# A change to a kernel

A Trainium2 kernel in raw Bass for eight cores. Each change is traced through the code before it is run; then its result is given, and at the end why.

## The inputs

The reference program's inputs, by name, type and shape, before any split over the cores:

~~~text
L0_attn_x: float32 [1, 8192, 2048]
L0_attn_Wq: float32 [2048, 2048]
L0_attn_Wk: float32 [512, 2048]
L0_attn_Wv: float32 [512, 2048]
L0_attn_Wo: float32 [2048, 2048]
L0_ffn_W_router: float32 [2048, 8]
L0_ffn_W_gate: float32 [2048, 5504]
L0_ffn_W_up: float32 [2048, 5504]
L0_ffn_W_down: float32 [5504, 2048]
L0_ffn_sA_gate: float32 [2048, 8]
L0_ffn_sB_gate: float32 [8, 5504]
L0_ffn_sA_up: float32 [2048, 8]
L0_ffn_sB_up: float32 [8, 5504]
L0_ffn_sA_down: float32 [5504, 8]
L0_ffn_sB_down: float32 [8, 2048]
L0_ffn_A_gate: float32 [8, 2048, 8]
L0_ffn_B_gate: float32 [8, 8, 5504]
L0_ffn_A_up: float32 [8, 2048, 8]
L0_ffn_B_up: float32 [8, 8, 5504]
L0_ffn_A_down: float32 [8, 5504, 8]
L0_ffn_B_down: float32 [8, 8, 2048]
L0_ffn_expert_bias: float32 [8]
~~~

## The kernel

This version passes the check below. Parts that the changes do not touch are left out, as marked.

~~~python
import math
import numpy as np
import ml_dtypes
from contextlib import ExitStack
import concourse.bass as bass
import concourse.mybir as mybir
from concourse.bass_utils import run_bass_kernel_spmd
F32 = mybir.dt.float32
BF16 = mybir.dt.bfloat16
AF = mybir.ActivationFunctionType
ALU = mybir.AluOpType
AX = mybir.AxisListType
BF = ml_dtypes.bfloat16
D = 2048
NT = 8192
NCORE = 8
TPC = NT // NCORE
NMY = TPC // 128
NALL = NT // 128
NH = 16
NKV = 4
HD = 128
KV = 512
DFF = 5504
NDFF = DFF // 128
T0 = 8
T1 = T0 + TPC // 128
NCB = D // 128
NG = NALL // 2
NU = 2 * NH
NQ = 4
NCH = 11
C_EPS_LN = 0
C_EPS_RMS = 1
C_QBIAS = 2
C_VNEPS = 4
RMS_EPS = float(np.finfo(np.float32).eps)
class Tally:
    def __init__(self):
        self.n = 0
    def up(self):
        self.n += 1
        return 1
def build():
    nc = bass.Bass("TRN2", target_bir_lowering=False, dynamic_dma_scratch_size=8192)
    x_my = nc.dram_tensor("x_my", [NT, D], F32, kind="ExternalInput").ap()
    wq_r = nc.dram_tensor("wq_r", [NH, 128, D], F32, kind="ExternalInput").ap()
    wk_r = nc.dram_tensor("wk_r", [NKV, 128, D], F32, kind="ExternalInput").ap()
    wvT = nc.dram_tensor("wvT", [D, KV], F32, kind="ExternalInput").ap()
    woT = nc.dram_tensor("woT", [D, D], F32, kind="ExternalInput").ap()
    wg_r = nc.dram_tensor("wg_r", [NDFF, 128, D], F32, kind="ExternalInput").ap()
    wu_r = nc.dram_tensor("wu_r", [NDFF, 128, D], F32, kind="ExternalInput").ap()
    wd = nc.dram_tensor("wd", [DFF, D], F32, kind="ExternalInput").ap()
    rup = nc.dram_tensor("rup", [D, 152], F32, kind="ExternalInput").ap()
    vbg = nc.dram_tensor("vbg", [72, DFF], F32, kind="ExternalInput").ap()
    vbu = nc.dram_tensor("vbu", [72, DFF], F32, kind="ExternalInput").ap()
    udn = nc.dram_tensor("udn", [DFF, 72], F32, kind="ExternalInput").ap()
    vbd = nc.dram_tensor("vbd", [72, D], F32, kind="ExternalInput").ap()
    ebias = nc.dram_tensor("ebias", [128, 8], F32, kind="ExternalInput").ap()
    eye = nc.dram_tensor("eye", [128, 128], BF16, kind="ExternalInput").ap()
    out = nc.dram_tensor("out", [TPC, D], F32, kind="ExternalOutput").ap()
    qtd = nc.dram_tensor("qtd", [128, NH * TPC], BF16, kind="Internal").ap()
    vnd = nc.dram_tensor("vnd", [128, NKV * TPC], BF16, kind="Internal").ap()
    dnd = [nc.dram_tensor(f"dnd{i}", [4, 512], F32, kind="Internal").ap() for i in range(2)]
    rdd = [nc.dram_tensor(f"rdd{i}", [1, 512], F32, kind="Internal").ap() for i in range(2)]
    ctx = ExitStack()
    def ps(st, name, shape, dt):
        return st.enter_context(nc.psum_tensor(name, shape, dt))
    def sem(name):
        return ctx.enter_context(nc.semaphore(name))
    def at(off, name, shape, dt):
        return nc.alloc_sbuf_tensor_at(name, shape, dt, offset=off)
    CONST0 = 8320
    R0 = CONST0 + 1792
# ... lines 75 to 82 left out
    nshift = at(CONST0 + 1344, "nshift", [128, 8], F32)
# ... lines 84 to 87 left out
    ln3 = [at(CONST0 + 1696 + 32 * i, f"ln3_{i}", [128, 8], F32) for i in range(2)]
# ... lines 89 to 99 left out
    KVp = KV_sb[:, :].rearrange("p (k w) -> p k w", k=2 * NKV)
    xown = lambda cb: KVp[:, cb // 4, 3072 + (cb % 4) * TPC: 3072 + (cb % 4 + 1) * TPC]
    wqb = lambda h: KVp[:, 4 + h % 8 // 2, 3072 + 2048 * (h % 2):3072 + 2048 * (h % 2 + 1)]
    xs = [at(KV0 + 16384 * (4 + i) + 6144, f"xs{i}", [128, D], F32) for i in range(2)]
    xbuf = lambda t: xs[t - 2] if t in (2, 3) else xa[t % 2]
    vnh = lambda t: KVp[:, t - T0, 2048:2560]
    vnT_own = KVp[:, :, 2560:3072]
    YT_sb = at(R0, "YT_sb", [128, NH * TPC], BF16)
    qth = [at(R0 + 32768 + 2048 * i, f"qth{i}", [128, TPC], BF16) for i in range(2)]
    vnT_sb = at(R0 + 36864, "vnT_sb", [128, NKV * TPC], BF16)
    P_sb = [at(R0 + 45056 + 3072 * i, f"P_sb{i}", [128, 1536], BF16) for i in range(8)]
    pacc_sb = at(R0 + 69632, "pacc_sb", [128, 1536], F32)
    phl_sb = at(R0 + 75776, "phl_sb", [128, 1024], BF16)
    yraw_sb = at(R0 + 77824, "yraw_sb", [128, 512], F32)
    dnc_sb = at(R0 + 79872, "dnc_sb", [128, 512], F32)
    rdn_sb = at(R0 + 81920, "rdn_sb", [128, 512], F32)
    dv_sb = at(R0 + 83968, "dv_sb", [128, 512], F32)
    yv_sb = at(R0 + 86016, "yv_sb", [128, 512], BF16)
    dred_sb = at(R0 + 87040, "dred_sb", [128, 16], F32)
    rc_sb = at(R0 + 87104, "rc_sb", [128, 8], F32)
    wo_sb = at(KV0, "wo_sb", [128, NCB * D], BF16)
    xa2 = [at(UP0 + 8192 * i, f"xa2_{i}", [128, D], F32) for i in range(2)]
    xn2b = at(UP0 + 16384, "xn2b", [128, D], BF16)
    xn2T = at(TOP0, "xn2T", [128, NCB * TPC], BF16)
    L0 = R0 + 32768
    vbg_sb = at(L0, "vbg_sb", [72, DFF], BF16)
    vbu_sb = at(L0 + 11008, "vbu_sb", [72, DFF], BF16)
    vbd_sb = at(L0 + 22016, "vbd_sb", [72, D], BF16)
    t2s_sb = at(L0 + 26112, "t2s_sb", [72, TPC], BF16)
    udn_sb = at(L0 + 28160, "udn_sb", [128, NDFF * 72], BF16)
    rup_sb = at(L0 + 34368, "rup_sb", [128, NCB * 152], BF16)
    tgu_sb = at(L0 + 39232, "tgu_sb", [72, 3 * TPC], BF16)
    tgu = [at(L0 + 45376 + 448 * i, f"tgu{i}", [128, 216], BF16) for i in range(2)]
    GAP0 = UP0 + 22528
    SM0 = GAP0 + 8192
    bst3 = at(SM0, "bst3", [128, NMY * 24], F32)
    r_ex = [at(SM0 + 768 + 224 * i, f"r_ex{i}", [128, 8], F32) for i in range(2)]
    r_sc = [at(SM0 + 800 + 224 * i, f"r_sc{i}", [128, 8], F32) for i in range(2)]
    r_bi = [at(SM0 + 832 + 224 * i, f"r_bi{i}", [128, 8], F32) for i in range(2)]
    r_mx = [at(SM0 + 864 + 224 * i, f"r_mx{i}", [128, 8], F32) for i in range(2)]
    r_sum = [at(SM0 + 896 + 224 * i, f"r_sum{i}", [128, 8], F32) for i in range(2)]
    r_w9 = [at(SM0 + 928 + 224 * i, f"r_w9{i}", [128, 16], F32) for i in range(2)]
    hid = at(KV0, "hid", [128, NDFF * TPC], BF16)
    WGU = [GAP0, R0, R0 + 8192, R0 + 16384]
    wg_sb = [at(a, f"wg_sb{i}", [128, D], BF16) for i, a in enumerate(WGU)]
    wu_sb = [at(a + 4096, f"wu_sb{i}", [128, D], BF16) for i, a in enumerate(WGU)]
    WDQ = [R0 + 24576, R0 + 28672] + [R0 + 4096 * i for i in range(6)] + [L0 + 4096 * i for i in range(5)]
    wdq_sb = [at(a, f"wdq_sb{i}", [128, 4 * 512], BF16) for i, a in enumerate(WDQ)]
    ffn_sb = xn2T
    x2r = [at(a, f"x2r{i}", [128, D], F32) for i, a in enumerate((L0 + 28160, L0 + 36352, GAP0))]
    aC = ExitStack()
    tp_ps = [ps(aC, f"tp_ps{i}", [128, 1024], BF16) for i in range(2)]
    kq_ps = [ps(aC, f"kq_ps{i}", [128, 512], F32) for i in range(3)]
    ssq_ps = ps(aC, "ssq_ps", [128, 512], F32)
    vnT_ps = ssq_ps[:, 0:256].bitcast(BF16)
    v_ps = [ps(aC, f"v_ps{i}", [128, KV], F32) for i in range(2)]
    aC.close()
    bC = ExitStack()
    S_ps = [ps(bC, f"S_ps{i}", [128, 1536], F32) for i in range(2)]
    yT_ps = ps(bC, "yT_ps", [128, 512], F32)
    dn_ps = ps(bC, "dn_ps", [128, 512], F32)
    bC.close()
    cw = ExitStack()
    cps = [ps(cw, f"cps{i}", [128, 512], F32) for i in range(6)]
    ctp = ps(cw, "ctp", [128, 1024], BF16)
    rps = ps(cw, "rps", [128, 152], F32)
    tgT_ps = ctp[0:72, 0:384]
    cw.close()
    d1P = ExitStack()
# ... lines 169 to 174 left out
    opb = [ps(d2P, f"opb{i}", [128, 512], F32) for i in range(NMY)]
    ops = [opb[i] for i in (6, 7, 2, 3, 0, 1, 4, 5)]
    eye_in, ebias_in, consts_set = sem("eye_in"), sem("ebias_in"), sem("consts_set")
    x_in = [sem(f"x_in{i}") for i in range(4)]
# ... lines 179 to 190 left out
    pv_done, y_done, yraw_done = sem("pv_done"), sem("y_done"), sem("yraw_done")
    pacc_done, phl_done, dnc_done, yv_done = sem("pacc_done"), sem("phl_done"), sem("dnc_done"), sem("yv_done")
    dnd_out, dred_in, rc_done, rdd_out, rdn_in = sem("dnd_out"), sem("dred_in"), sem("rc_done"), sem("rdd_out"), sem("rdn_in")
    dot_done, dot_read, corr_done = sem("dot_done"), sem("dot_read"), sem("corr_done")
    xr_in = [sem("xr_in0"), sem("xr_in1")]
    wo_in, wo_done = sem("wo_in"), sem("wo_done")
    c_var, c_rstd, x2c_done, x2_stored = sem("c_var"), sem("c_rstd"), sem("x2c_done"), sem("x2_stored")
    c2_var, c2_neg = sem("c2_var"), sem("c2_neg")
    xn2_done, x2tp_done, xn2T_done = sem("xn2_done"), sem("x2tp_done"), sem("xn2T_done")
    rup_in, lora_in = sem("rup_in"), sem("lora_in")
    r_mm, lex_done, tgu_done = sem("r_mm"), sem("lex_done"), sem("tgu_done")
    tgT_mm, tgT_done = sem("tgT_mm"), sem("tgT_done")
    wgu_in = [sem(f"wgu_in{i}") for i in range(4)]
    gu_done, silu_done, hid_done, t2_done = sem("gu_done"), sem("silu_done"), sem("hid_done"), sem("t2_done")
    t2s_done = sem("t2s_done")
    wd_in = [sem(f"wd_in{i}") for i in range(13)]
    dch_done, q_done, ffn_done, fst_done = sem("dch_done"), sem("q_done"), sem("ffn_done"), sem("fst_done")
    x2_in = [sem(f"x2_in{i}") for i in range(3)]
    d_var, d_neg, d_rstd, out_done, out_stored = sem("d_var"), sem("d_neg"), sem("d_rstd"), sem("out_done"), sem("out_stored")
    dve_seq = sem("dve_seq")
    act_seq = sem("act_seq")
    SEQ = [(n, nh) for nh in range(2) for n in range(3)] + [(n, nh) for n in range(3, NDFF) for nh in range(2)]
    LAST = {n: max(s for s, k in enumerate(SEQ) if k[0] == n) for n in range(NDFF)}
    NS = len(SEQ)
    NB = NALL // 4
    JOBS = [("k", b, j) for b in range(4) for j in range(NKV)] + [("q", hf, h) for h in range(NH) for hf in range(2)] \
        + [("k", b, j) for b in range(4, NB) for j in range(NKV)]
    JOB = {k: i for i, k in enumerate(JOBS)}
    Q0 = JOB["q", 0, 0]
    USES = []
    for b in range(NB):
        i = JOB["k", b, 0]
        if b == 2:
            USES += [("vn", 8), ("job", i), ("vn", 9), ("job", i + 1), ("vn", 10), ("job", i + 2)]
        elif b == 3:
            USES += [("job", JOB["k", 2, 3]), ("vn", 11), ("vn", 12), ("job", i), ("vn", 13), ("job", i + 1),
                     ("vn", 14), ("job", i + 2), ("job", i + 3)]
            USES += [("job", Q0 + k) for k in range(2 * NH - 1)]
        else:
            if b == 4:
                USES += [("job", i - 1), ("vn", 15)]
            USES += [("job", i + j) for j in range(NKV)]
    FREED = {k: i + 1 for i, k in enumerate(USES)}
    NKT = NU * NALL
    NX = (NKT + 2) // 3
    tiles = lambda X: range(3 * X, min(3 * X + 3, NKT))
    DVE_X, ROUNDS, DOTS = [], {}, {}
    LAST_X = [(NALL * u + NALL - 1) // 3 for u in range(NU)]
    for u in range(NU):
# ... lines 240 to 243 left out
        for lo, hi in ((xa_ - 1, inside[1]), (inside[5], inside[9]), (inside[13], inside[17]), (inside[18], end)):
            after = inside[3] if hi == inside[1] else hi
            ks = [T for X in range(max(lo, 0), hi + 1) if X not in DVE_X[u] for T in tiles(X) if T // NALL == u]
            ROUNDS[after] = (u, ks, hi == inside[1], hi == end)
        if u >= 1:
            DOTS[inside[1]] = u - 1
    NADD = len(DVE_X[0]) - 1
    assert sorted(T for u, ks, a, z in ROUNDS.values() for T in ks) == \
        [T for T in range(NKT) if T // 3 not in DVE_X[T // NALL]]
    ROUND_N = {X: i + 1 for i, X in enumerate(sorted(ROUNDS))}
    UNIT_R = [ROUND_N[LAST_X[u]] for u in range(NU)]
    SUMMED = {T // 3: ROUND_N[X] for X in sorted(ROUNDS) for T in ROUNDS[X][1]}
    ADDED = {X: NADD * u + max(k, 1) for u in range(NU) for k, X in enumerate(DVE_X[u])}
    USED = {X: X + 1 for X in range(NX)}
    Y_N = {u: i + 1 for i, u in enumerate(u for u in range(NU) if u % 3 != 2)}
    cat = lambda ap, c: ap.rearrange("p (c o) -> p c o", c=c)
    rows = lambda ap: ap.rearrange("(c p) o -> p c o", p=128)
    def sync(s):
        for t in range(NALL):
# ... lines 263 to 271 left out
            if t >= 4:
                s.wait_ge(xn_done, t - 1 if t >= 6 else t - 3)
            if t == 4:
                s.wait_ge(wk_in[0], 16)
# ... lines 276 to 297 left out
            s.wait_ge(rc_done, u + 1)
            s.dma_start(out=rdd[u % 2].rearrange("o (p c) -> p (o c)", c=4), in_=rc_sb[:, 4:8]).then_inc(rdd_out, 16)
            s.wait_ge(rdd_out, 16 * (u + 1))
            s.wait_ge(corr_done, u)
            s.dma_start(out=rdn_sb[:, :], in_=rdd[u % 2].broadcast_to([128, 512])).then_inc(rdn_in, 16)
        for t in range(NMY):
            b = t % 2
            s.wait_ge(x2c_done, 4 * (t + 1))
            s.dma_start(out=out[t * 128:(t + 1) * 128, :], in_=xa2[b][:, :]).then_inc(x2_stored, 16)
            if t + 2 < NMY:
                s.wait_ge(x2_stored, 16 * (t + 1))
                s.wait_ge(xn2_done, 2 * (t + 1))
                s.dma_start(out=xa2[b][:, :], in_=x_my[(T0 + t + 2) * 128:(T0 + t + 3) * 128, :]).then_inc(xr_in[b], 16)
        s.wait_ge(x2_stored, 16 * NMY)
        s.wait_ge(t2s_done, 1)
        s.wait_ge(gu_done, NS)
        for q in range(3):
            s.dma_start(out=x2r[q][:, :], in_=out[q * 128:(q + 1) * 128, :]).then_inc(x2_in[q], 16)
        for q in range(NMY):
            for hf in range(2):
                s.wait_ge(out_done, 2 * q + hf + 1)
                s.dma_start(out=out[q * 128:(q + 1) * 128, hf * 1024:(hf + 1) * 1024],
                            in_=x2r[q % 3][:, hf * 1024:(hf + 1) * 1024]).then_inc(out_stored, 16)
            if q + 3 < NMY:
                s.wait_ge(out_stored, 32 * (q + 1))
                s.dma_start(out=x2r[q % 3][:, :], in_=out[(q + 3) * 128:(q + 4) * 128, :]).then_inc(x2_in[q % 3], 16)
        s.wait_ge(out_stored, 32 * NMY)
    def gpsimd(g):
        for c in range(4):
            g.dma_start(out=cat(wv_sb[:, c * 4 * KV:(c + 1) * 4 * KV], 4), in_=rows(wvT)[:, 4 * c:4 * c + 4, :]).then_inc(wv_in[c], 16)
        for j in range(NKV):
            g.dma_start(out=wk_sb[:, j * D:(j + 1) * D], in_=wk_r[j]).then_inc(wk_in[j], 16)
        for h in range(NH):
            if h < 8:
                g.wait_ge(xn_done, 7 + h)
            else:
                g.wait_ge(kq_done, Q0 + 2 * (h - 8) + 2)
            g.dma_start(out=wqb(h), in_=wq_r[h]).then_inc(wq_in[h % 8], 16)
        for cb in range(NCB):
            g.wait_ge(dn_done, UNIT_R[15] + cb)
            g.dma_start(out=wo_sb[:, cb * D:(cb + 1) * D], in_=woT[cb * 128:(cb + 1) * 128, :]).then_inc(wo_in, 16)
        def gate_up(n):
            g.dma_start(out=cat(wg_sb[n % 4][:, :], NCB), in_=rows(wg_r[n])).then_inc(wgu_in[n % 4], 16)
            g.dma_start(out=cat(wu_sb[n % 4][:, :], NCB), in_=rows(wu_r[n])).then_inc(wgu_in[n % 4], 16)
        def down(n):
            j, ch = divmod(n, NCH)
            f0 = ch * 4
            nd = min(4, NDFF - f0)
            g.dma_start(out=cat(wdq_sb[n % 13][:, 0:nd * 512], nd),
                        in_=rows(wd[f0 * 128:(f0 + nd) * 128, j * 512:(j + 1) * 512])).then_inc(wd_in[n % 13], 16)
        g.wait_ge(dn_done, UNIT_R[23])
        gate_up(0)
        g.wait_ge(corr_done, NU)
        g.dma_start(out=cat(rup_sb[:, :], NCB), in_=rows(rup)).then_inc(rup_in, 16)
        g.dma_start(out=vbg_sb[:, :], in_=vbg).then_inc(lora_in, 16)
        g.dma_start(out=vbu_sb[:, :], in_=vbu).then_inc(lora_in, 16)
        g.dma_start(out=cat(udn_sb[:, :], NDFF), in_=rows(udn)).then_inc(lora_in, 16)
        g.dma_start(out=vbd_sb[:, :], in_=vbd).then_inc(lora_in, 16)
        g.wait_ge(wo_done, 4 * NMY)
        for n in range(1, 4):
            gate_up(n)
        for n in range(4, NDFF):
            if n == 8:
                down(0)
                down(1)
            g.wait_ge(gu_done, LAST[n - 4] + 1)
            gate_up(n)
        g.wait_ge(gu_done, NS)
        for n in range(2, 13):
            down(n)
        for n in range(13, NQ * NCH):
            g.wait_ge(dch_done, n - 12)
            down(n)
    def vector(v):
        dv = Tally()
        def x_stats(t):
            if t >= NALL:
                return
            st = lnA[t % 4]
            v.wait_ge(x_in[t % 4], 16 * (t // 4 + 1))
            for k in range(4):
                v.bn_stats(bst1[:, 6 * k:6 * k + 6], xbuf(t)[:, k * 512:(k + 1) * 512]).then_inc(dve_seq, dv.up())
            v.wait_ge(dve_seq, dv.n)
            v.bn_aggr(st[:, 0:2], bst1[:, :]).then_inc(a_var, 1)
            v.wait_ge(a_var, t + 1)
            v.tensor_scalar(st[:, 4:5], st[:, 0:1], -1.0, None, ALU.mult).then_inc(a_neg, 1)
        def xT_out(t):
            if t >= NALL:
                return
            b, k = divmod(t, 4)
            for r in range(2):
                v.wait_ge(xtr_done, 2 * t + r + 1)
                if T0 <= t < T1:
                    v.tensor_copy(KVp[:, 2 * r:2 * r + 2, 3072:7168].rearrange("p k (c q) -> p k c q", c=4)[:, :, :, (t - T0) * 128:(t - T0 + 1) * 128],
                                  tp_ps[r][:, :].rearrange("p (k c q) -> p k c q", k=2, c=4)).then_inc(xnT_done, 1)
                    continue
                if b == 1 or t >= T1 + 4:
                    v.wait_ge(v_done, t - 3)
                    v.wait_ge(kq_done, JOB["k", b - 1, NKV - 1] + 1)
                v.tensor_copy(cat(xnT_sb[:, :], NCB)[:, 8 * r:8 * r + 8, k * 128:(k + 1) * 128],
                              cat(tp_ps[r][:, :], 8)).then_inc(xnT_done, 1)
        def scale(i):
            kind, b, j = JOBS[i]
            v.wait_ge(rr_done, i + 1)
            if kind == "k":
                if b == T1 // 4 + 1:
                    v.wait_ge(vn_stored, 16)
                dst = KVh[:, j, b * 512:(b + 1) * 512]
            else:
                k = i - Q0
                if k >= 2:
                    v.wait_ge(q_stored[k % 2], 16 * (k // 2))
                dst = qst[k % 2][:, :]
            v.tensor_tensor(dst, kq_ps[i % 3][:, :], rr_sb[:, :], ALU.mult).then_inc(ssq_free, 1)
        def vn_scale(t):
            v.wait_ge(vsq_done, t - T0 + 1)
            v.tensor_reduce(rv4[t % 2][:, :], cat(qst[t % 2][:, :], NKV), AX.X, ALU.add).then_inc(vred_done, 1)
            v.wait_ge(rv_done, t - T0 + 1)
            r = rv4[t % 2][:, :].rearrange("p (h o) -> p h o", o=1).broadcast_to([128, NKV, 128])
            v.tensor_tensor(cat(vnh(t), NKV), cat(v_ps[t % 2][:, :], NKV), r, ALU.mult).then_inc(vnh_done, 1)
        def vnT_out(t):
            v.wait_ge(vnt_done, t - T0 + 1)
            dst = vnT_own.rearrange("p (j b) q -> p j b q", b=2)[:, :, (t - T0) // 4, (t % 4) * 128:(t % 4 + 1) * 128]
            v.tensor_copy(dst, cat(vnT_ps, NKV)).then_inc(ssq_free, 1)
        v.memset(consts_sb[:, :], 0.0).then_inc(dve_seq, dv.up())
        v.wait_ge(dve_seq, dv.n)
        v.memset(consts_sb[:, C_EPS_LN:C_EPS_LN + 1], 1e-5)
# ... lines 425 to 497 left out
        def vn_of(u):
            h, qb = divmod(u, 2)
            return vnT_sb[:, (h // NKV) * TPC + qb * 512: (h // NKV) * TPC + (qb + 1) * 512]
        def unit_end(u):
# ... lines 502 to 510 left out
            v.wait_ge(yraw_done, u + 1)
            v.tensor_tensor(yv_sb[:, :], yraw_sb[:, :], vn_of(u), ALU.mult).then_inc(yv_done, 1)
            v.wait_ge(dot_done, u + 1)
            v.tensor_tensor(dv_sb[:, :], dn_ps[:, :], vn_of(u), ALU.mult).then_inc(dot_read, 1)
            v.wait_ge(dot_read, u + 1)
            v.tensor_tensor(yraw_sb[:, :], yraw_sb[:, :], dv_sb[:, :], ALU.subtract).then_inc(dve_seq, dv.up())
        def inverse(u):
            v.wait_ge(dred_in, 16 * (u + 1))
            v.tensor_reduce(rc_sb[:, 0:4], dred_sb[:, :].rearrange("p (r c) -> p c r", r=4), AX.X, ALU.add).then_inc(dve_seq, dv.up())
            v.wait_ge(dve_seq, dv.n)
            v.reciprocal(rc_sb[:, 4:8], rc_sb[:, 0:4]).then_inc(rc_done, 1)
        def divide(u):
            h, qb = divmod(u, 2)
            v.wait_ge(rdn_in, 16 * (u + 1))
            v.wait_ge(dve_seq, dv.n)
            v.tensor_tensor(YT_sb[:, h * TPC + qb * 512: h * TPC + (qb + 1) * 512], yraw_sb[:, :], rdn_sb[:, :],
                            ALU.mult).then_inc(corr_done, 1)
        for u in range(NU):
            if u >= 1:
                unit_end(u - 1)
            for k, X in enumerate(DVE_X[u]):
                v.wait_ge(e_done, X + 1)
                P = P_sb[X % 8]
                if k == 0:
                    P0 = P
                elif k == 1:
                    v.tensor_tensor(pacc_sb[:, :], P0[:, :], P[:, :], ALU.add).then_inc(pacc_done, 1)
                else:
                    v.wait_ge(pacc_done, NADD * u + k - 1)
                    v.tensor_tensor(pacc_sb[:, :], P[:, :], pacc_sb[:, :], ALU.add).then_inc(pacc_done, 1)
                if k == 2 and u >= 1:
                    inverse(u - 1)
# ... lines 543 to 545 left out
            for k in range(1, 3):
                v.tensor_tensor(pacc_sb[:, 0:512], pacc_sb[:, 0:512], pacc_sb[:, k * 512:(k + 1) * 512], ALU.add).then_inc(dve_seq, dv.up())
                v.wait_ge(dve_seq, dv.n)
            v.tensor_copy(phl_sb[:, 0:512], pacc_sb[:, 0:512]).then_inc(dve_seq, dv.up())
            v.wait_ge(dve_seq, dv.n)
            v.tensor_tensor(phl_sb[:, 512:1024], pacc_sb[:, 0:512], phl_sb[:, 0:512], ALU.subtract).then_inc(phl_done, 1)
# ... lines 552 to 554 left out
        def router(t):
# ... lines 556 to 560 left out
            v.wait_ge(lex_done, t + 1)
            v.tensor_scalar(r_sc[b][:, :], r_ex[b][:, :], 1.0, None, ALU.add).then_inc(dve_seq, dv.up())
            v.wait_ge(dve_seq, dv.n)
            v.reciprocal(r_sc[b][:, :], r_sc[b][:, :]).then_inc(dve_seq, dv.up())
            v.wait_ge(dve_seq, dv.n)
            v.tensor_tensor(r_bi[b][:, :], r_sc[b][:, :], ebias_sb[:, :], ALU.add).then_inc(dve_seq, dv.up())
            v.wait_ge(dve_seq, dv.n)
            v.max(r_mx[b][:, :], r_bi[b][:, :]).then_inc(dve_seq, dv.up())
            v.wait_ge(dve_seq, dv.n)
            v.scalar_tensor_tensor(r_bi[b][:, :], r_bi[b][:, :], r_mx[b][:, 1:2], r_sc[b][:, :],
                                   ALU.is_ge, ALU.mult).then_inc(dve_seq, dv.up())
            v.wait_ge(dve_seq, dv.n)
            v.tensor_reduce(r_sum[b][:, 0:1], r_bi[b][:, :], AX.X, ALU.add).then_inc(dve_seq, dv.up())
            v.wait_ge(dve_seq, dv.n)
            v.tensor_scalar(r_sum[b][:, 1:2], r_sum[b][:, 0:1], 1e-8, None, ALU.add).then_inc(dve_seq, dv.up())
            v.wait_ge(dve_seq, dv.n)
            v.reciprocal(r_sum[b][:, 2:3], r_sum[b][:, 1:2]).then_inc(dve_seq, dv.up())
            v.wait_ge(dve_seq, dv.n)
            v.tensor_scalar(r_w9[b][:, 1:9], r_bi[b][:, :], r_sum[b][:, 2:3], 0.125, ALU.mult, ALU.mult).then_inc(dve_seq, dv.up())
            v.wait_ge(dve_seq, dv.n)
            if t >= 2:
                v.wait_ge(tgT_mm, t - 1)
            w9 = r_w9[b][:, 0:9].rearrange("p (u e r) -> p u e r", u=1, r=1)
            v.tensor_tensor(tgu[b][:, 0:144].rearrange("p (u e r) -> p u e r", u=2, r=8),
                            rps[:, 8:152].rearrange("p (u e r) -> p u e r", u=2, r=8),
                            w9.broadcast_to([128, 2, 9, 8]), ALU.mult)
            v.tensor_copy(tgu[b][:, 144:216].rearrange("p (u e r) -> p u e r", u=1, r=8),
                          w9.broadcast_to([128, 1, 9, 8])).then_inc(tgu_done, 1)
        for t in range(NMY):
            b = t % 2
            for oc in range(4):
                v.wait_ge(wo_done, 4 * t + oc + 1)
                v.bn_stats(bst1[:, 6 * oc:6 * oc + 6], cps[(4 * t + oc) % 6][:, :]).then_inc(dve_seq, dv.up())
                if oc == 0 and t >= 2:
                    router(t - 2)
            v.wait_ge(dve_seq, dv.n)
            v.bn_aggr(ln1[b][:, 0:2], bst1[:, :]).then_inc(c_var, 1)
            v.wait_ge(c_rstd, t + 1)
            v.wait_ge(xr_in[b], 16 * (t // 2 + 1))
            def residual(oc):
                x2 = xa2[b][:, oc * 512:(oc + 1) * 512]
                v.scalar_tensor_tensor(x2, cps[(4 * t + oc) % 6][:, :], ln1[b][:, 3:4], x2, ALU.mult, ALU.add).then_inc(x2c_done, 1)
            def stats(oc):
                v.wait_ge(x2c_done, 4 * t + oc + 1)
                v.bn_stats(bst2[:, 6 * oc:6 * oc + 6], xa2[b][:, oc * 512:(oc + 1) * 512]).then_inc(dve_seq, dv.up())
            residual(0)
            residual(1)
# ... lines 608 to 611 left out
            stats(2)
            stats(3)
            v.wait_ge(dve_seq, dv.n)
            v.bn_aggr(ln2[b][:, 0:2], bst2[:, :]).then_inc(c2_var, 1)
            v.wait_ge(c2_var, t + 1)
            v.tensor_scalar(ln2[b][:, 4:5], ln2[b][:, 0:1], -1.0, None, ALU.mult).then_inc(c2_neg, 1)
            v.scalar_tensor_tensor(nshift[:, t:t + 1], ln1[b][:, 0:1], -1.0, ln1[b][:, 3:4], ALU.mult, ALU.mult)
        for i, (n, nh) in enumerate(SEQ):
            if i == 0:
                router(NMY - 2)
            if i == 2:
                router(NMY - 1)
            v.wait_ge(silu_done, i + 1)
            h = hid[:, n * TPC + nh * 512: n * TPC + (nh + 1) * 512]
            v.tensor_tensor(h, h, ups[i % 2][:, :], ALU.mult).then_inc(hid_done, 1)
        v.wait_ge(t2_done, 1)
        v.wait_ge(tgT_done, NMY)
        v.tensor_tensor(t2s_sb[:, :], t2_ps[:, :], tgu_sb[:, 2 * TPC:3 * TPC], ALU.mult).then_inc(t2s_done, 1)
        for j in range(NQ):
            for q in range(NMY):
                b = q % 2
                v.wait_ge(ffn_done, j * NMY + q + 1)
                v.bn_stats(bst3[:, q * 24 + 6 * j:q * 24 + 6 * j + 6],
                           ffn_sb[:, q * D + j * 512: q * D + (j + 1) * 512]).then_inc(fst_done, 1)
                if j == NQ - 1:
                    v.wait_ge(fst_done, j * NMY + q + 1)
                    v.bn_aggr(ln3[b][:, 0:2], bst3[:, q * 24:(q + 1) * 24]).then_inc(d_var, 1)
                    v.wait_ge(d_var, q + 1)
                    v.tensor_scalar(ln3[b][:, 4:5], ln3[b][:, 0:1], -1.0, None, ALU.mult).then_inc(d_neg, 1)
                    v.wait_ge(x2_in[q % 3], 16 * (q // 3 + 1))
                    v.wait_ge(d_rstd, q + 1)
                    for hf in range(2):
                        x2 = x2r[q % 3][:, hf * 1024:(hf + 1) * 1024]
                        v.tensor_scalar(x2, x2, 1.0, ln3[b][:, 5:6], ALU.mult, ALU.add).then_inc(dve_seq, dv.up())
                        v.wait_ge(dve_seq, dv.n)
                        v.scalar_tensor_tensor(x2, ffn_sb[:, q * D + hf * 1024: q * D + (hf + 1) * 1024], ln3[b][:, 3:4],
                                               x2, ALU.mult, ALU.add).then_inc(out_done, 1)
    def scalar(a):
        ac = Tally()
        def rstd(dst, src, tmp, scale, eps):
            a.activation(tmp, src, AF.Ln, scale=scale, bias=eps).then_inc(act_seq, ac.up())
            a.wait_ge(act_seq, ac.n)
            return a.activation(dst, tmp, AF.Exp, scale=-0.5)
        ln_eps = consts_sb[:, C_EPS_LN:C_EPS_LN + 1]
        rms_eps = consts_sb[:, C_EPS_RMS:C_EPS_RMS + 1]
        def x_norm(t):
            if t >= NALL:
                return
            st = lnA[t % 4]
            a.wait_ge(a_var, t + 1)
            rstd(st[:, 3:4], st[:, 1:2], st[:, 2:3], 1.0, ln_eps).then_inc(act_seq, ac.up())
            a.wait_ge(a_neg, t + 1)
            a.wait_ge(act_seq, ac.n)
            a.activation(st[:, 5:6], st[:, 4:5], AF.Copy, scale=st[:, 3:4]).then_inc(act_seq, ac.up())
            a.wait_ge(act_seq, ac.n)
            if t >= 2:
                a.wait_ge(xtr_done, 2 * (t - 1))
            a.activation(xn[t % 2][:, :], xbuf(t)[:, :], AF.Identity, scale=st[:, 3:4], bias=st[:, 5:6]).then_inc(xn_done, 1)
        def v_out(t):
            a.wait_ge(v_done, t + 1)
            if T0 <= t < T1:
                a.activation(qst[t % 2][:, :], v_ps[t % 2][:, :], AF.Square).then_inc(vsq_done, 1)
            elif T1 <= t < T1 + 4:
                a.wait_ge(vnt_done, NMY)
            elif T1 + 4 <= t < T1 + 8:
                a.wait_ge(vn_stored, 16)
            a.activation(KVh[:, :, NT + t * 128:NT + (t + 1) * 128], cat(v_ps[t % 2][:, :], NKV), AF.Copy).then_inc(vev_done, 1)
        def v_norm(t):
            a.wait_ge(vred_done, t - T0 + 1)
            rstd(rv4[t % 2][:, :], rv4[t % 2][:, :], rv4[t % 2][:, :], 1.0, consts_sb[:, C_VNEPS:C_VNEPS + 1]).then_inc(rv_done, 1)
        def square(i):
            a.wait_ge(kq_done, i + 1)
            if i >= 2:
                a.wait_ge(ssq_done, i - 1)
            a.activation(sq_sb[i % 2][:, :], kq_ps[i % 3][:, :], AF.Square).then_inc(sq_done, 1)
        def root(i):
            a.wait_ge(ssq_done, i + 1)
            a.activation(ssq_ps[:, :], ssq_ps[:, :], AF.Ln, scale=1.0 / HD, bias=rms_eps).then_inc(act_seq, ac.up())
            a.wait_ge(act_seq, ac.n)
            if JOBS[i][0] == "q":
                a.activation(rr_sb[:, :], ssq_ps[:, :], AF.Exp, scale=-0.5, bias=consts_sb[:, C_QBIAS:C_QBIAS + 1]).then_inc(rr_done, 1)
            else:
                a.activation(rr_sb[:, :], ssq_ps[:, :], AF.Exp, scale=-0.5).then_inc(rr_done, 1)
        a.dma_start(out=eye_sb[:, :], in_=eye).then_inc(eye_in, 16)
        a.dma_start(out=ebias_sb[:, :], in_=ebias).then_inc(ebias_in, 16)
# ... lines 697 to 768 left out
        def router_exp(t):
            a.wait_ge(r_mm, t + 1)
            if t >= 2:
                a.wait_ge(tgu_done, t - 1)
            a.activation(r_ex[t % 2][:, :], rps[:, 0:8], AF.Exp, scale=-1.0).then_inc(lex_done, 1)
        def factors_out(t):
            a.wait_ge(tgT_mm, t + 1)
            a.activation(cat(tgu_sb[:, :], 3)[:, :, t * 128:(t + 1) * 128], cat(tgT_ps, 3), AF.Copy).then_inc(tgT_done, 1)
        def xn2T_out(t, r):
            a.wait_ge(x2tp_done, 2 * t + r + 1)
            a.activation(cat(xn2T[:, :], NCB)[:, r * 8:(r + 1) * 8, t * 128:(t + 1) * 128], cat(ctp[:, :], 8),
                         AF.Copy).then_inc(xn2T_done, 1)
        for t in range(NMY):
            b = t % 2
# ... lines 783 to 789 left out
            a.wait_ge(c_var, t + 1)
            rstd(ln1[b][:, 3:4], ln1[b][:, 1:2], ln1[b][:, 2:3], 1.0, ln_eps).then_inc(c_rstd, 1)
            a.wait_ge(c2_var, t + 1)
            rstd(ln2[b][:, 3:4], ln2[b][:, 1:2], ln2[b][:, 2:3], 1.0, ln_eps).then_inc(act_seq, ac.up())
            a.wait_ge(c2_neg, t + 1)
            a.wait_ge(act_seq, ac.n)
            a.activation(ln2[b][:, 5:6], ln2[b][:, 4:5], AF.Copy, scale=ln2[b][:, 3:4]).then_inc(act_seq, ac.up())
            a.wait_ge(act_seq, ac.n)
            if t >= 1:
                a.wait_ge(x2tp_done, 2 * t)
            for hf in range(2):
                a.activation(xn2b[:, hf * 1024:(hf + 1) * 1024], xa2[b][:, hf * 1024:(hf + 1) * 1024], AF.Identity,
                             scale=ln2[b][:, 3:4], bias=ln2[b][:, 5:6]).then_inc(xn2_done, 1)
        for i, (n, nh) in enumerate(SEQ):
            if i == 0:
                router_exp(NMY - 2)
                factors_out(NMY - 3)
            if i == 1:
                xn2T_out(NMY - 1, 0)
            if i == 2:
                xn2T_out(NMY - 1, 1)
                router_exp(NMY - 1)
                factors_out(NMY - 2)
            if i == 3:
                factors_out(NMY - 1)
            a.wait_ge(gu_done, i + 1)
            if n == 32 and nh == 0:
                a.wait_ge(x2_stored, 16 * NMY)
            a.activation(hid[:, n * TPC + nh * 512: n * TPC + (nh + 1) * 512], gps[i % 2][:, :], AF.Silu).then_inc(silu_done, 1)
        for j in range(NQ):
            for q in range(NMY):
                a.wait_ge(q_done, j * NMY + q + 1)
                a.activation(ffn_sb[:, q * D + j * 512: q * D + (j + 1) * 512], ops[q][:, :], AF.Copy).then_inc(ffn_done, 1)
                if j == NQ - 1:
                    b = q % 2
                    a.wait_ge(d_var, q + 1)
                    if q >= 2:
                        a.wait_ge(out_done, 2 * (q - 1))
                    rstd(ln3[b][:, 3:4], ln3[b][:, 1:2], ln3[b][:, 2:3], 1.0, ln_eps).then_inc(act_seq, ac.up())
                    a.wait_ge(d_neg, q + 1)
                    a.wait_ge(act_seq, ac.n)
                    a.activation(ln3[b][:, 5:6], ln3[b][:, 4:5], AF.Identity, scale=ln3[b][:, 3:4],
                                 bias=nshift[:, q:q + 1]).then_inc(d_rstd, 1)
    def tensor(te):
        def x_transposes(t):
            if t >= NALL:
                return
            te.wait_ge(xn_done, t + 1)
            for r in range(2):
                if t >= 1:
                    te.wait_ge(xnT_done, 2 * (t - 1) + r + 1)
                for j in range(8):
                    c = r * 8 + j
                    mm = te.transpose(tp_ps[r][:, j * 128:(j + 1) * 128], xn[t % 2][:, c * 128:(c + 1) * 128], eye_sb[:, :])
                mm.then_inc(xtr_done, 1)
        def v_mm(t):
            if t >= 2:
                te.wait_ge(vev_done, t - 1)
            if T0 + 2 <= t < T1 + 2:
                te.wait_ge(vnh_done, t - 1 - T0)
            for cb in range(NCB):
# ... lines 851 to 854 left out
                if T0 <= t < T1:
                    lhs = xown(cb)[:, (t - T0) * 128:(t - T0 + 1) * 128]
                else:
                    lhs = xnT_sb[:, cb * 512 + (t % 4) * 128: cb * 512 + (t % 4 + 1) * 128]
                mm = te.matmul(v_ps[t % 2][:, :], lhs, wv_sb[:, cb * KV:(cb + 1) * KV], start=(cb == 0), stop=(cb == NCB - 1))
            mm.then_inc(v_done, 1)
        def vn_transposes(t):
            te.wait_ge(vnh_done, t - T0 + 1)
            if FREED["vn", t] >= 2:
                te.wait_ge(ssq_free, FREED["vn", t] - 1)
            for j in range(NKV):
                mm = te.transpose(vnT_ps[:, j * 128:(j + 1) * 128], vnh(t)[:, j * 128:(j + 1) * 128], eye_sb[:, :])
            mm.then_inc(vnt_done, 1)
# ... lines 868 to 885 left out
        def squares_sum(i):
            te.wait_ge(sq_done, i + 1)
            if FREED["job", i] >= 2:
                te.wait_ge(ssq_free, FREED["job", i] - 1)
            te.matmul(ssq_ps[:, :], ones_sb[:, :], sq_sb[i % 2][:, :], start=True, stop=True).then_inc(ssq_done, 1)
# ... lines 891 to 980 left out
        def dots(u):
            te.wait_ge(yv_done, u + 1)
            te.wait_ge(dnc_done, u + 1)
            te.matmul(dn_ps[:, :], ones_sb[:, :], yv_sb[:, :], start=True, stop=True).then_inc(dot_done, 1)
        late = None
        for i in range(NX + 2):
# ... lines 987 to 1004 left out
            X = i - 2
# ... lines 1006 to 1019 left out
        def x2_transposes(t, r):
            te.wait_ge(xn2_done, 2 * t + r + 1)
            if t + r >= 1:
                te.wait_ge(xn2T_done, 2 * t + r)
            if r == 0 and t >= 2:
                te.wait_ge(tgT_done, t - 1)
            for j in range(8):
                c = r * 8 + j
                mm = te.transpose(ctp[:, j * 128:(j + 1) * 128], xn2b[:, c * 128:(c + 1) * 128], eye_sb[:, :])
            mm.then_inc(x2tp_done, 1)
        def router_mm(t):
            te.wait_ge(rup_in, 16)
            te.wait_ge(xn2T_done, 2 * t + 2)
            if t >= 1:
                te.wait_ge(tgu_done, t)
            for cb in range(NCB):
                mm = te.matmul(rps[:, :], xn2T[:, cb * TPC + t * 128: cb * TPC + (t + 1) * 128],
                               rup_sb[:, cb * 152:(cb + 1) * 152], start=(cb == 0), stop=(cb == NCB - 1))
            mm.then_inc(r_mm, 1)
        def factors_T(t):
            te.wait_ge(tgu_done, t + 1)
            if t >= 1:
                te.wait_ge(tgT_done, t)
            for k in range(3):
                mm = te.transpose(tgT_ps[:, k * 128:(k + 1) * 128], tgu[t % 2][:, k * 72:(k + 1) * 72], eye_sb[:, :])
            mm.then_inc(tgT_mm, 1)
# ... lines 1046 to 1067 left out
        def t2_mm(i):
            n, nh = SEQ[i]
            te.wait_ge(hid_done, i + 1)
            return te.matmul(t2_ps[:, nh * 512:(nh + 1) * 512], udn_sb[:, n * 72:(n + 1) * 72],
                             hid[:, n * TPC + nh * 512: n * TPC + (nh + 1) * 512], start=(n == 0), stop=(n == NDFF - 1))
# ... lines 1073 to 1108 left out
        def down_mm(n, q):
            ch = n % NCH
            for dd in range(min(4, NDFF - ch * 4)):
                f = ch * 4 + dd
                mm = te.matmul(ops[q][:, :], hid[:, f * TPC + q * 128: f * TPC + (q + 1) * 128],
                               wdq_sb[n % 13][:, dd * 512:(dd + 1) * 512], start=(f == 0), stop=False)
            return mm
        def down_lora(j, q):
            te.matmul(ops[q][:, :], t2s_sb[:, q * 128:(q + 1) * 128], vbd_sb[:, j * 512:(j + 1) * 512],
                      start=False, stop=True).then_inc(q_done, 1)
        for j in range(NQ - 1):
            for ch in range(NCH):
                n = j * NCH + ch
                te.wait_ge(wd_in[n % 13], 16 * (n // 13 + 1))
                for q in range(NMY):
# ... lines 1124 to 1127 left out
                    if ch == 0 and j >= 1:
                        te.wait_ge(ffn_done, (j - 1) * NMY + q + 1)
                    mm = down_mm(n, q)
                    if ch == NCH - 1:
# ... lines 1132 to 1134 left out
        for q in range(NMY):
            te.wait_ge(ffn_done, (j - 1) * NMY + q + 1)
            for ch in range(NCH):
                n = j * NCH + ch
# ... lines 1139 to 1187 left out
def kernel(**inputs):
    in_maps = prep_inputs(inputs)
    nc = build()
    res = run_bass_kernel_spmd(nc, in_maps, core_ids=list(range(NCORE)))
    out = np.concatenate([np.asarray(r["out"]) for r in res.results], axis=0)
    return out.reshape(1, NT, D).astype(np.float32)
~~~

## The check

Each version is built for the chip and then run in the instruction-level simulator with its race detector on. The run must end, and the outputs must be finite and agree with the reference within bounds. A version can fail by a data race, a semaphore race, a deadlock, NaN or inf, wrong values, a read of memory that it has not written, or a refusal by the build. The simulator fills memory that was never written with NaN and refuses most reads of bytes that still belong to an earlier tile.

## Change 1, to the kernel above

~~~diff
--- before.py
+++ after.py
@@ -140,13 +140,14 @@
     r_sum = [at(SM0 + 896 + 224 * i, f"r_sum{i}", [128, 8], F32) for i in range(2)]
     r_w9 = [at(SM0 + 928 + 224 * i, f"r_w9{i}", [128, 16], F32) for i in range(2)]
     hid = at(KV0, "hid", [128, NDFF * TPC], BF16)
-    WGU = [GAP0, R0, R0 + 8192, R0 + 16384]
+    WGU = [GAP0, R0 + 79488, R0, R0 + 8192]
     wg_sb = [at(a, f"wg_sb{i}", [128, D], BF16) for i, a in enumerate(WGU)]
     wu_sb = [at(a + 4096, f"wu_sb{i}", [128, D], BF16) for i, a in enumerate(WGU)]
     WDQ = [R0 + 24576, R0 + 28672] + [R0 + 4096 * i for i in range(6)] + [L0 + 4096 * i for i in range(5)]
     wdq_sb = [at(a, f"wdq_sb{i}", [128, 4 * 512], BF16) for i, a in enumerate(WDQ)]
     ffn_sb = xn2T
     x2r = [at(a, f"x2r{i}", [128, D], F32) for i, a in enumerate((L0 + 28160, L0 + 36352, GAP0))]
+    scd = at(R0 + 79488, "scd", [128, 3 * 512], F32)
     aC = ExitStack()
     tp_ps = [ps(aC, f"tp_ps{i}", [128, 1024], BF16) for i in range(2)]
     kq_ps = [ps(aC, f"kq_ps{i}", [128, 512], F32) for i in range(3)]
@@ -206,7 +207,9 @@
     wd_in = [sem(f"wd_in{i}") for i in range(13)]
     dch_done, q_done, ffn_done, fst_done = sem("dch_done"), sem("q_done"), sem("ffn_done"), sem("fst_done")
     x2_in = [sem(f"x2_in{i}") for i in range(3)]
-    d_var, d_neg, d_rstd, out_done, out_stored = sem("d_var"), sem("d_neg"), sem("d_rstd"), sem("out_done"), sem("out_stored")
+    d_var, d_rstd, out_done, out_stored = sem("d_var"), sem("d_rstd"), sem("out_done"), sem("out_stored")
+    d_shift = sem("d_shift")
+    scaled_done, outg_done, outg_stored = sem("scaled_done"), sem("outg_done"), sem("outg_stored")
     dve_seq = sem("dve_seq")
     act_seq = sem("act_seq")
     SEQ = [(n, nh) for nh in range(2) for n in range(3)] + [(n, nh) for n in range(3, NDFF) for nh in range(2)]
@@ -313,7 +316,7 @@
         s.wait_ge(gu_done, NS)
         for q in range(3):
             s.dma_start(out=x2r[q][:, :], in_=out[q * 128:(q + 1) * 128, :]).then_inc(x2_in[q], 16)
-        for q in range(NMY):
+        for q in range(NMY - 1):
             for hf in range(2):
                 s.wait_ge(out_done, 2 * q + hf + 1)
                 s.dma_start(out=out[q * 128:(q + 1) * 128, hf * 1024:(hf + 1) * 1024],
@@ -321,7 +324,13 @@
             if q + 3 < NMY:
                 s.wait_ge(out_stored, 32 * (q + 1))
                 s.dma_start(out=x2r[q % 3][:, :], in_=out[(q + 3) * 128:(q + 4) * 128, :]).then_inc(x2_in[q % 3], 16)
-        s.wait_ge(out_stored, 32 * NMY)
+        q = NMY - 1
+        for n, c in enumerate((3, 1, 2)):
+            s.wait_ge(out_done, 2 * q + n + 1)
+            s.dma_start(out=out[q * 128:(q + 1) * 128, c * 512:(c + 1) * 512],
+                        in_=x2r[q % 3][:, c * 512:(c + 1) * 512]).then_inc(out_stored, 16)
+        s.wait_ge(out_stored, 32 * q + 48)
+        s.wait_ge(outg_stored, 16)
     def gpsimd(g):
         for c in range(4):
             g.dma_start(out=cat(wv_sb[:, c * 4 * KV:(c + 1) * 4 * KV], 4), in_=rows(wvT)[:, 4 * c:4 * c + 4, :]).then_inc(wv_in[c], 16)
@@ -353,8 +362,9 @@
         g.dma_start(out=vbu_sb[:, :], in_=vbu).then_inc(lora_in, 16)
         g.dma_start(out=cat(udn_sb[:, :], NDFF), in_=rows(udn)).then_inc(lora_in, 16)
         g.dma_start(out=vbd_sb[:, :], in_=vbd).then_inc(lora_in, 16)
+        gate_up(1)
         g.wait_ge(wo_done, 4 * NMY)
-        for n in range(1, 4):
+        for n in range(2, 4):
             gate_up(n)
         for n in range(4, NDFF):
             if n == 8:
@@ -368,6 +378,11 @@
         for n in range(13, NQ * NCH):
             g.wait_ge(dch_done, n - 12)
             down(n)
+        q = NMY - 1
+        x2 = x2r[q % 3][:, 0:512]
+        g.wait_ge(x2_in[q % 3], 16 * (q // 3 + 1))
+        g.wait_ge(scaled_done, 1)
+        g.tensor_tensor(x2, x2, scd[:, 0:512], ALU.add).then_inc(outg_done, 1)
     def vector(v):
         dv = Tally()
         def x_stats(t):
@@ -627,25 +642,48 @@
         v.wait_ge(t2_done, 1)
         v.wait_ge(tgT_done, NMY)
         v.tensor_tensor(t2s_sb[:, :], t2_ps[:, :], tgu_sb[:, 2 * TPC:3 * TPC], ALU.mult).then_inc(t2s_done, 1)
-        for j in range(NQ):
+        for j in range(NQ - 1):
             for q in range(NMY):
-                b = q % 2
                 v.wait_ge(ffn_done, j * NMY + q + 1)
                 v.bn_stats(bst3[:, q * 24 + 6 * j:q * 24 + 6 * j + 6],
                            ffn_sb[:, q * D + j * 512: q * D + (j + 1) * 512]).then_inc(fst_done, 1)
-                if j == NQ - 1:
-                    v.wait_ge(fst_done, j * NMY + q + 1)
-                    v.bn_aggr(ln3[b][:, 0:2], bst3[:, q * 24:(q + 1) * 24]).then_inc(d_var, 1)
-                    v.wait_ge(d_var, q + 1)
-                    v.tensor_scalar(ln3[b][:, 4:5], ln3[b][:, 0:1], -1.0, None, ALU.mult).then_inc(d_neg, 1)
-                    v.wait_ge(x2_in[q % 3], 16 * (q // 3 + 1))
-                    v.wait_ge(d_rstd, q + 1)
-                    for hf in range(2):
-                        x2 = x2r[q % 3][:, hf * 1024:(hf + 1) * 1024]
-                        v.tensor_scalar(x2, x2, 1.0, ln3[b][:, 5:6], ALU.mult, ALU.add).then_inc(dve_seq, dv.up())
-                        v.wait_ge(dve_seq, dv.n)
-                        v.scalar_tensor_tensor(x2, ffn_sb[:, q * D + hf * 1024: q * D + (hf + 1) * 1024], ln3[b][:, 3:4],
-                                               x2, ALU.mult, ALU.add).then_inc(out_done, 1)
+        def shift_scale(q, src):
+            b = q % 2
+            v.bn_stats(bst3[:, q * 24 + 18:q * 24 + 24], src).then_inc(fst_done, 1)
+            v.wait_ge(fst_done, (NQ - 1) * NMY + q + 1)
+            v.bn_aggr(ln3[b][:, 0:2], bst3[:, q * 24:(q + 1) * 24]).then_inc(d_var, 1)
+            v.wait_ge(d_var, q + 1)
+            v.tensor_scalar(ln3[b][:, 4:5], ln3[b][:, 0:1], -1.0, None, ALU.mult).then_inc(dve_seq, dv.up())
+            v.wait_ge(dve_seq, dv.n)
+            v.wait_ge(d_rstd, q + 1)
+            return v.scalar_tensor_tensor(ln3[b][:, 5:6], ln3[b][:, 4:5], ln3[b][:, 3:4], nshift[:, q:q + 1], ALU.mult, ALU.add)
+        for q in range(NMY - 1):
+            b = q % 2
+            v.wait_ge(q_done, (NQ - 1) * NMY + q + 1)
+            shift_scale(q, ops[q][:, :]).then_inc(dve_seq, dv.up())
+            v.wait_ge(x2_in[q % 3], 16 * (q // 3 + 1))
+            v.wait_ge(dve_seq, dv.n)
+            v.wait_ge(ffn_done, (NQ - 1) * NMY + q + 1)
+            for hf in range(2):
+                x2 = x2r[q % 3][:, hf * 1024:(hf + 1) * 1024]
+                v.tensor_scalar(x2, x2, 1.0, ln3[b][:, 5:6], ALU.mult, ALU.add).then_inc(dve_seq, dv.up())
+                v.wait_ge(dve_seq, dv.n)
+                v.scalar_tensor_tensor(x2, ffn_sb[:, q * D + hf * 1024: q * D + (hf + 1) * 1024], ln3[b][:, 3:4],
+                                       x2, ALU.mult, ALU.add).then_inc(out_done, 1)
+        q = NMY - 1
+        b = q % 2
+        x2q = lambda c: x2r[q % 3][:, c * 512:(c + 1) * 512]
+        v.wait_ge(q_done, NQ * NMY)
+        shift_scale(q, ops[q][:, :]).then_inc(d_shift, 1)
+        v.wait_ge(x2_in[q % 3], 16 * (q // 3 + 1))
+        v.wait_ge(d_shift, 1)
+        v.tensor_scalar(x2q(3), x2q(3), 1.0, ln3[b][:, 5:6], ALU.mult, ALU.add).then_inc(dve_seq, dv.up())
+        v.wait_ge(dve_seq, dv.n)
+        v.scalar_tensor_tensor(x2q(3), ops[q][:, :], ln3[b][:, 3:4], x2q(3),
+                               ALU.mult, ALU.add).then_inc(out_done, 1)
+        for c in range(1, 3):
+            v.wait_ge(scaled_done, c + 1)
+            v.tensor_tensor(x2q(c), x2q(c), scd[:, c * 512:(c + 1) * 512], ALU.add).then_inc(out_done, 1)
     def scalar(a):
         ac = Tally()
         def rstd(dst, src, tmp, scale, eps):
@@ -816,20 +854,30 @@
             if n == 32 and nh == 0:
                 a.wait_ge(x2_stored, 16 * NMY)
             a.activation(hid[:, n * TPC + nh * 512: n * TPC + (nh + 1) * 512], gps[i % 2][:, :], AF.Silu).then_inc(silu_done, 1)
+        def last_norm(q):
+            b = q % 2
+            if q < NMY - 1:
+                a.wait_ge(fst_done, (NQ - 1) * NMY + q + 1)
+                a.activation(ffn_sb[:, (q + 1) * D - 512:(q + 1) * D], ops[q][:, :], AF.Copy).then_inc(ffn_done, 1)
+            a.wait_ge(d_var, q + 1)
+            if q >= 2:
+                a.wait_ge(out_done, 2 * (q - 1))
+            rstd(ln3[b][:, 3:4], ln3[b][:, 1:2], ln3[b][:, 2:3], 1.0, ln_eps).then_inc(d_rstd, 1)
         for j in range(NQ):
             for q in range(NMY):
+                if j == NQ - 1:
+                    last_norm(q)
+                    continue
                 a.wait_ge(q_done, j * NMY + q + 1)
                 a.activation(ffn_sb[:, q * D + j * 512: q * D + (j + 1) * 512], ops[q][:, :], AF.Copy).then_inc(ffn_done, 1)
-                if j == NQ - 1:
-                    b = q % 2
-                    a.wait_ge(d_var, q + 1)
-                    if q >= 2:
-                        a.wait_ge(out_done, 2 * (q - 1))
-                    rstd(ln3[b][:, 3:4], ln3[b][:, 1:2], ln3[b][:, 2:3], 1.0, ln_eps).then_inc(act_seq, ac.up())
-                    a.wait_ge(d_neg, q + 1)
-                    a.wait_ge(act_seq, ac.n)
-                    a.activation(ln3[b][:, 5:6], ln3[b][:, 4:5], AF.Identity, scale=ln3[b][:, 3:4],
-                                 bias=nshift[:, q:q + 1]).then_inc(d_rstd, 1)
+        q = NMY - 1
+        b = q % 2
+        a.wait_ge(d_shift, 1)
+        for c in range(3):
+            a.activation(scd[:, c * 512:(c + 1) * 512], ffn_sb[:, q * D + c * 512: q * D + (c + 1) * 512], AF.Identity,
+                         scale=ln3[b][:, 3:4], bias=ln3[b][:, 5:6]).then_inc(scaled_done, 1)
+        a.wait_ge(outg_done, 1)
+        a.dma_start(out=out[q * 128:(q + 1) * 128, 0:512], in_=x2r[q % 3][:, 0:512]).then_inc(outg_stored, 16)
     def tensor(te):
         def x_transposes(t):
             if t >= NALL:
~~~

### Trace

1. Hunks in order.
   - WGU: slots become GAP0, R0+79488, R0, R0+8192. `scd` is new at R0+79488, 3*512 F32 (6144 B).
   - Semaphores: `d_neg` goes; `d_shift`, `scaled_done`, `outg_done`, `outg_stored` arrive.
   - sync: the store loop is cut to seven tiles. Tile 7 is stored as column blocks 3, 1, 2, and the final waits change.
   - gpsimd: `gate_up(1)` moves before `wo_done`, and an add into `x2r[1][:, 0:512]` comes at the end.
   - vector: j=3 is rebuilt with `shift_scale`, reading `ops[q]` in PSUM.
   - scalar: `last_norm`, three `scd` activations and one DMA.

2. Slot 1 layout. It spans R0+79488 to R0+87680. The second `tgu` ends at L0+45376+896 = R0+79040, 448 B below, and `x2r[1]` ends at R0+77312. It overlaps the last 384 B of `yraw_sb`, all of `dnc_sb`, `rdn_sb`, `dv_sb`, `yv_sb`, `dred_sb` and `rc_sb` (to R0+87136). The region above 87136 is bounded by KV0, whose definition is in the left-out lines 75 to 82. No printed buffer based on R0 lies there.

3. Is anything in that overlap still live when `gate_up(1)` is issued? The Pool queue has passed `g.wait_ge(corr_done, NU)`. `divide(31)` raises it on completion after reading `yraw_sb` and `rdn_sb`, having waited `rdn_in`. `rc_sb` was read by the DMA that sync waits for with `rdd_out`, before the DMA that raises `rdn_in`. `dv_sb` and `yv_sb` have their reads before that through `dot_done` and vector order. `dred_sb` is reduced before `rc_done`. The `dnc_sb` store sits partly in left-out sync lines, but `dred_in` depends on the stored rows. That closes the early load: unlike the old R0+0, slot 1 is not under `YT_sb` (R0 to R0+32768), which is still being read.

4. Do the rotated slots collide with the `down` buffers? Slots 2 and 3 cover R0 to R0+16384. They load after `wo_done` 32, so `YT_sb` is dead. `down(0)` and `down(1)` go to R0+24576 and R0+28672, clear of both. `down(2)` onward follows `gu_done` NS. Use n=5 reloads slot 1 after `LAST[1] + 1`; the last use is n=41. `wgu_in[1]` still gets 32 per use in the same order on the queue.

5. Who owns the `scd` bytes before scalar writes them? Slot 1's last reader is the gate/up matmul, and scalar waited `gu_done` up to NS in its SiLU loop. WDQ stops at L0+20480, far below. Each third of `scd` is written by an activation before its reader waits `scaled_done` 1, 2 or 3.

6. Vector j=3, q=0. `fst_done` stands at 24 after the first loop. Vector waits `q_done` 25, `bn_stats` reads `ops[0]`, and `fst_done` becomes 25. Scalar's `last_norm(0)` waits `fst_done` 25, then copies `ops[0]` into columns 1536 to 2047 of tile 0; `ffn_done` becomes 25. Could the two readers meet in one PSUM bank, an error by the Trainium skill's PSUM page even for two reads? The semaphore fires after `bn_stats` completes, so they are serial. TensorE meanwhile writes another bank, since each of the eight `opb` tiles is 2 KiB.

7. Continuing q=0: `bn_aggr` raises `d_var` 1. Vector negates the mean and waits `dve_seq`, then waits `d_rstd` 1. Scalar needs only `d_var` 1 for `rstd`, so there is no cycle. The shift is (-mean)*rstd + nshift, the formula of the removed activation. It raises `dve_seq`, which is waited before use. `ffn_done` 25 precedes the two halves; `out_done` becomes 2.

8. Middle trip, q=4, b=0: could `ln3[0]` be overwritten early? Scalar's new rstd waits `out_done` 6, so tile 2's products are complete. The `bn_aggr` write follows vector's wait on `d_rstd` 3, after scalar's read of the variance for q=2. The cells 4:5 and 5:6 are now read only by vector in this range, and their q=2 reads completed under waited `dve_seq` counts. `x2_in[1]` is at 32 for q=4.

9. `nshift` is now read by vector itself, and its write carries no increment. The Trainium skill warns that consecutive DVE ops without a semaphore may read stale, one intervening op removing it. Here hundreds of vector instructions and many waits on later vector increments lie between, so the write has landed.

10. Last tile, q=7. `last_norm(7)` skips the copy, waits `d_var` 8 and `out_done` 12 (tile 5 done), and raises `d_rstd` 8. Vector raises `d_shift` 1 without needing `ffn_done`, whose final value is 31. Does anything printed ask for 32? Vector asks for at most 24+6+1 = 31, and TensorE at most 24.

11. Scalar then reads `ffn_sb` tile 7, columns 0 to 1535, which it wrote itself. Is that same-engine read ordered? Vector's bn_stats waited `ffn_done` 8, 16 and 24 for those writes, and `d_shift` follows, so the wait carries it. It also covers `ln3[1][:, 3:4]` (through `d_rstd`) and `5:6`. The unwritten columns 1536 to 2047 hold no j=3 result, but block 3 comes from `ops[7]`, so they are not read.

12. Vector block 3: `x2_in[1]` 48 (loads for q = 1, 4, 7), add shift, wait, then `ops[7]`*rstd + x2. Only one input is PSUM, and `out_done` becomes 15. Blocks 1 and 2 wait `scaled_done` 2 and 3, giving 16 and 17. Since `scd` already contains bias and scale, x2 + `scd` is the same value.

13. Pool: waits `x2_in[1]` 48 and `scaled_done` 1, then adds block 0, raising `outg_done`. Operands are SBUF F32, legal there. Block 0 is disjoint from vector's blocks, so an engine-port block only costs time. Could the Pool queue stall earlier? Its last wait is `dch_done` 31 for n=43, raised by TensorE independently of the tail.

14. Stores: tiles 0 to 6 give 14*16 = 224. Sync waits `out_done` 15, 16, 17 for c = 3, 1, 2, matching the write order, then `out_stored` 224+48 = 272, the sum of all issued. The tile-7 load is still issued at q=4 after 160, all of the stores issued by then. Scalar stores block 0 after `outg_done`; sync waits `outg_stored` 16. Load-before-store on those DRAM rows holds through `x2_in`.

15. Semaphores: net three more. Each new one is incremented by a single engine or a single DMA. No printed line still names `d_neg`.

16. Weighing: no fault is found. The riskiest access is the early `gate_up(1)` write over attention scratch, closed by `g.wait_ge(corr_done, NU)`. Next is the second reader of `ops[q]`, closed by scalar's `fst_done` wait. The remainder of doubt is KV0 and the left-out lines. The forecast is a pass.

Verdict before the run: it passes the check (chance of passing: 88 in 100).

### Result

The version passed the check. It also gave the right result on a Trainium2 chip.

## Why change 1 passed

A near version was refused by the build:

~~~text
AssertionError: tensor_scalar on nc.gpsimd: op0=add and op1=pow must each be one of bypass, add, subtract, mult, max, min, is_equal, is_gt, is_ge, is_le, is_lt, the Pool engine's TENSOR_SCALAR op set (neuron-cc: NCC_IXCG966 "Instruction engine check failed (Pool)"; a bit-vector op pair is a Vector-engine-only form there, NCC_IBIR766). not_equal and the bit-vector ops run on nc.vector.tensor_scalar; divide, pow, mod and abs_max on neither engine's tensor_scalar
  line 1237, in kernel: nc = build()
  line 1192, in build: block.gpsimd(gpsimd)
  line 386, in gpsimd: g.tensor_scalar(ln3[b][:, 3:4], ln3[b][:, 1:2], 1e-5, -0.5, ALU.add, ALU.pow).then_inc(d_rstd, 1)
~~~

From that version to this one:

~~~diff
--- before.py
+++ after.py
@@ -379,10 +379,4 @@
             g.wait_ge(dch_done, n - 12)
             down(n)
-        for q in range(NMY):
-            b = q % 2
-            g.wait_ge(d_var, q + 1)
-            if q >= 2:
-                g.wait_ge(out_done, 2 * (q - 1))
-            g.tensor_scalar(ln3[b][:, 3:4], ln3[b][:, 1:2], 1e-5, -0.5, ALU.add, ALU.pow).then_inc(d_rstd, 1)
         q = NMY - 1
         x2 = x2r[q % 3][:, 0:512]
@@ -861,12 +855,19 @@
                 a.wait_ge(x2_stored, 16 * NMY)
             a.activation(hid[:, n * TPC + nh * 512: n * TPC + (nh + 1) * 512], gps[i % 2][:, :], AF.Silu).then_inc(silu_done, 1)
+        def last_norm(q):
+            b = q % 2
+            if q < NMY - 1:
+                a.wait_ge(fst_done, (NQ - 1) * NMY + q + 1)
+                a.activation(ffn_sb[:, (q + 1) * D - 512:(q + 1) * D], ops[q][:, :], AF.Copy).then_inc(ffn_done, 1)
+            a.wait_ge(d_var, q + 1)
+            if q >= 2:
+                a.wait_ge(out_done, 2 * (q - 1))
+            rstd(ln3[b][:, 3:4], ln3[b][:, 1:2], ln3[b][:, 2:3], 1.0, ln_eps).then_inc(d_rstd, 1)
         for j in range(NQ):
             for q in range(NMY):
                 if j == NQ - 1:
-                    if q == NMY - 1:
-                        break
-                    a.wait_ge(fst_done, j * NMY + q + 1)
-                else:
-                    a.wait_ge(q_done, j * NMY + q + 1)
+                    last_norm(q)
+                    continue
+                a.wait_ge(q_done, j * NMY + q + 1)
                 a.activation(ffn_sb[:, q * D + j * 512: q * D + (j + 1) * 512], ops[q][:, :], AF.Copy).then_inc(ffn_done, 1)
         q = NMY - 1
~~~

The riskiest new access is `gate_up(1)`. It now loads into R0+79488 before `g.wait_ge(wo_done, 4 * NMY)`, over attention scratch such as `rdn_sb` and `dv_sb`. The kept `g.wait_ge(corr_done, NU)` protects it: `divide` raises `corr_done` when its product has read `yraw_sb` and `rdn_sb`. The old slot at R0 lay under `YT_sb`, which the `wo` matmuls still read; the new one does not.

At the tail, `last_norm` waits `fst_done` before copying `ops[q]`, so the vector and scalar reads of that PSUM bank follow one another.

The near version differs in who forms the reciprocal root. Its Pool loop used `g.tensor_scalar(..., 1e-5, -0.5, ALU.add, ALU.pow)`. The message decides that case: Pool's `tensor_scalar` set lacks pow, and `nc.vector.tensor_scalar` lacks it too. The passing version removes that loop and has `last_norm` call `rstd`, an `AF.Ln` followed by an `AF.Exp` on the scalar engine. Pool keeps only `g.tensor_tensor` with `ALU.add` on SBUF F32 operands, which built. The refused build has no run; its semaphore order was not run.

The trace in hindsight. The forecast was right. Step 3 decided it, with step 6 closing the PSUM bank. One number is false: step 2's "ends at L0+45376+896 = R0+79040, 448 B below". The second `tgu` starts at L0+45824 and holds 216 BF16 values, 432 B, so it ends at R0+79024, 464 B below the slot; the conclusion stands. The other counts hold on recounting, such as 25 for `fst_done`, 31 for `ffn_done` and 272 for `out_stored`. Step 2's bound by KV0, step 3's `dnc_sb` store, step 10's TensorE limit of 24 and step 13's source of `dch_done` rest on left-out lines; the pass settles these doubts for the simulator, and the chip gave the right result.

To carry over. When a weight load is moved ahead of a wait into reused scratch, check that the remaining wait follows the last read of every overlapped buffer. When a `tensor_scalar` moves to Pool, check each of its ops against the set the message lists.
